# A change to a kernel

A Trainium2 kernel in raw Bass. Each change is traced through the code before it is run; then its result is given, and at the end why.

## The inputs

From the reference program:

~~~python
kernel_name = 'mk_xattn_ffn_d2_seqx_r4_8605e3'
~~~

The reference program's inputs, by name, type and shape:

~~~text
x: float32 [4, 512, 512]
ctx_1024: float32 [4, 64, 256]
mask_BxS2_bf1: bool [4, 64]
L0_xattn_Wq: float32 [512, 2048]
L0_xattn_Wk: float32 [256, 1024]
L0_xattn_Wv: float32 [256, 1024]
L0_xattn_Wo: float32 [2048, 512]
L0_ffn_gate_weight: float32 [8, 512]
L0_ffn_gate_up_weights: float32 [8, 704, 512]
L0_ffn_down_weights: float32 [8, 512, 352]
L0_ffn_shared_gate_up: float32 [1408, 512]
L0_ffn_shared_down: float32 [512, 704]
L1_xattn_Wq: float32 [512, 2048]
L1_xattn_Wk: float32 [256, 2048]
L1_xattn_Wv: float32 [256, 2048]
L1_xattn_Wo: float32 [2048, 512]
L1_xattn_gq: float32 [128]
L1_xattn_gk: float32 [128]
L1_ffn_gate_w: float32 [8, 512]
L1_ffn_w1: float32 [8, 352, 512]
L1_ffn_w2: float32 [8, 352, 512]
L1_ffn_w3: float32 [8, 512, 352]
L1_ffn_sw1: float32 [704, 512]
L1_ffn_sw2: float32 [704, 512]
L1_ffn_sw3: float32 [512, 704]
~~~

## The kernel

This version passes the check below. Parts that the changes do not touch are left out, as marked.

~~~python
from contextlib import ExitStack
import concourse.bass as bass
from concourse import mybir
ALU = mybir.AluOpType
ACT = mybir.ActivationFunctionType
F32 = mybir.dt.float32
F32R = mybir.dt.float32r
I32 = mybir.dt.int32
U8 = mybir.dt.uint8
AX = mybir.AxisListType.X
P = 128
B, T, D = 4, 512, 512
KC = D // P
NT = B * T // P
# ... lines 15 to 23 left out
E, F = 8, 352
NJ = 2
FC = -(-F // P)
LAP = FC * P - F
MAX_BLOCKS = (2 * NT * P + E * (P - 1)) // P
# ... lines 29 to 34 left out
def after(eng, sem, value):
    if not isinstance(value, int) or value > 0:
        eng.wait_ge(sem, value)
class Chain:
    def __init__(self, eng, sem):
        self.eng, self.sem, self.n = eng, sem, 0
    def __call__(self, ins):
        self.n += 1
        ins.then_inc(self.sem, 1)
        self.eng.wait_ge(self.sem, self.n)
def names(ctx, nc, tag):
    def sb(name, shape, dt=F32):
        return ctx.enter_context(nc.sbuf_tensor(f"{tag}_{name}", shape, dt))
    def ps(name, shape, dt=F32):
        return ctx.enter_context(nc.psum_tensor(f"{tag}_{name}", shape, dt))
    sems = []
    def sem(name):
        sems.append(nc.alloc_semaphore(f"{tag}_{name}"))
        return sems[-1]
# ... lines 54 to 64 left out
SBUF_END = 229344
PREP_AT = SBUF_END - 4 * E * KC * 2 * F
def load_group(sp, first, ctx_t, wk, wv, s_group):
    cols = first[1].shape[2]
    sp.dma_start(first[0][:], ctx_t.rearrange("(c p) n -> p c n", p=P)).then_inc(s_group[0], 16)
    for to, of in zip(first[1:], (wk, wv)):
        sp.dma_start(to[:], of.rearrange("(c p) n -> p c n", p=P)[:, :, 0:cols]).then_inc(s_group[1], 16)
def prep(nc, tag, kv_heads, ctx_t, wk, wv, wq_t, wo, gq, gk, mask, a_d, v_d, early, gk_pair, first, s_group,
# ... lines 73 to 77 left out
    with ExitStack() as ctx:
        sb, ps, sem = names(ctx, nc, tag)
# ... lines 80 to 135 left out
        def _(sp):
# ... lines 137 to 147 left out
            for par in range(2):
                sp.sem_inc(s_vstored[par], STORES)
# ... lines 150 to 153 left out
            def step(g, par, i, last):
                if last >= 3:
                    sp.wait_ge(s_vproj, g + 2)
                    load_kv(g + 3, 1 - par)
                for half in range(2):
                    heads = slice(half * HG // 2, (half + 1) * HG // 2)
                    sp.wait_ge(s_vcopy, HG * g + heads.stop + 1)
                    if kept is not None:
                        sp.dma_start(kept[1][S:P, (g * HG + heads.start) // 2], v_st[0:S, par, 0, heads.start + 1]
                                     ).then_inc(s_vstored[par], 16)
                    for b in STORED:
                        sp.dma_start(v_d[b, bass.ds(g * HG + heads.start, HG // 2)].rearrange("h s n -> s h n"),
                                     v_st[(b % 2) * S:(b % 2 + 1) * S, par, b // 2, heads]).then_inc(
                                         s_vstored[par], 16)
                if last >= 2:
                    sp.wait_ge(s_aunit, HG * (g + 1))
                    sp.wait_ge(s_vunit, HG * (g + 1))
                    load_qo(g + 2, par)
# ... lines 172 to 175 left out
        def _(pe):
# ... lines 177 to 217 left out
            def step(g, par, i, last):
                if last:
                    project(g + 1, 1 - par, i + par)
                pe.wait_ge(s_wqo[par], 32 * (i + 1))
                pe.wait_ge(s_v, g + 2)
                units(g, par, range(1))
                if last:
                    key_sums(g + 1)
                units(g, par, range(1, HG))
# ... lines 227 to 230 left out
        def _(act):
            act.sem_inc(s_acopy, 1)
            for par in range(2):
                act.sem_inc(s_astored[par], A_STORES)
# ... lines 235 to 260 left out
            def step(g, par, i, last):
                if last:
                    squares(g + 1)
                act.wait_ge(s_astored[par], A_STORES * (i + 1))
                a_copies(g, par, range(1))
                if last:
                    roots(g + 1)
                a_copies(g, par, range(1, HG // 2))
                stores(g, par, 0)
                a_copies(g, par, range(HG // 2, HG))
                stores(g, par, 1)
# ... lines 272 to 279 left out
        def _(dve):
            dve.sem_inc(s_vcopy, 1)
            dve.sem_inc(s_k, GK)
            dve.sem_inc(s_v, 1)
# ... lines 284 to 292 left out
            if normed:
                dve.sem_inc(s_rs, 1)
                dve.tensor_tensor(g_sb[:], gq_sb[:], gk_sb[:], ALU.mult).then_inc(s_g, 1)
            def projected(g, par):
                dve.wait_ge(s_kproj, g + 1)
                if normed:
                    dve.tensor_scalar(kT[:, par], k_ps[:, :, 0:BS], g_sb[:, 0:1], None, ALU.mult).then_inc(s_sq, 1)
# ... lines 300 to 303 left out
            def normalise(g, par, heads):
                if normed:
                    dve.wait_ge(s_root, g + 1)
                    for h in heads:
                        dve.reciprocal(krs[:, h], krs[:, h]).then_inc(s_rec, 1)
                        dve.wait_ge(s_rec, GK * g + h + 1)
                        dve.tensor_tensor(kT[:, par, h], kT[:, par, h], krs[:, h], ALU.mult).then_inc(s_k, 1)
                    if GK - 1 in heads:
                        dve.wait_ge(s_k, GK * (g + 2))
                        dve.sem_inc(s_rs, 1)
            def v_copies(g, par, some):
                for u in some:
# ... lines 316 to 319 left out
                    dve.tensor_tensor(v_st[:, par, :, u, :], unit_ps[:, 0, :].rearrange("p (a n) -> p a n", a=2),
                                      maskcol[:].unsqueeze(2).to_broadcast([P, 2, D]), ALU.mult).then_inc(s_vcopy, 1)
            def step(g, par, i, last):
                if last:
                    projected(g + 1, 1 - par)
                dve.wait_ge(s_vstored[par], STORES * (i + 1))
                v_copies(g, par, range(2))
                if last:
                    normalise(g + 1, 1 - par, range(GK // 2))
                v_copies(g, par, range(2, 3))
                if last:
                    normalise(g + 1, 1 - par, range(GK // 2, GK))
                v_copies(g, par, range(3, HG))
# ... lines 333 to 347 left out
def moments(dve, sem, count, x, stats, mv, carrier):
# ... lines 349 to 353 left out
    dve.tensor_scalar(mv[:, 1:2], mv[:, 1:2], EPS, None, ALU.add).then_inc(sem, 1)
def tiles(eng, step, unrolled=False):
# ... lines 356 to 367 left out
def attend(nc, tag, x, s_x, a_raw, v_raw, s_wqraw, x_in, x_out, xn_out, a_d, v_d, mask, ident, s_ident, y2,
           zero_rows=None, kept=False, ahead=None):
    normed = s_wqraw is not None
    with ExitStack() as ctx:
        sb, ps, sem = names(ctx, nc, tag)
# ... lines 373 to 444 left out
        s_sum = sem("sum")
# ... lines 446 to 451 left out
        s_y = sem("y")
        s_store = sem("store")
# ... lines 454 to 470 left out
        def _(sp):
# ... lines 472 to 479 left out
            sp.sem_inc(s_keep, 16)
            sp.sem_inc(s_store, 16)
# ... lines 482 to 488 left out
            if kept:
                for i in range(PARTS):
                    sp.sem_inc(s_araw[i], 16)
                    sp.sem_inc(s_vraw[i], 16)
            ahead(sp)
            def step(t, j, b, left):
                if left >= 4 and not (isinstance(t, int) and t == 0):
                    sp.dma_start(x[:, (j + 3) % TB], x_in[bass.ds((t + 3) * P, P), :]).then_inc(
                        s_x[(j + 3) % TB], 16)
                if normed and j == 1 and left >= 4:
                    for half in range(2):
                        sp.wait_ge(s_alo[half], 2 * (b + 1))
                    load_a(b + 1)
                    for half in range(2):
                        sp.wait_ge(s_vlo[half], 2 * (b + 1))
                    load_v(b + 1)
                if not normed and (t == 0 or j == 2):
                    nxt = b + 1 if t == 0 else b + 2
                    if nxt < B:
                        for half in range(2):
                            sp.wait_ge(s_alo[half], 2 * nxt)
                        load_a(nxt)
                if not normed and j == 0 and b + 1 < B:
                    for half in range(2):
                        sp.wait_ge(s_vlo[half], 2 * (b + 1))
                    load_v(b + 1)
                if zero_rows is not None and left >= TB:
                    sp.wait_ge(s_zero, 1)
                    sp.dma_start(zero_rows[bass.ds(t * ZERO_BLOCKS * P, ZERO_BLOCKS * P), :].rearrange(
                        "(n p) d -> p n d", p=P), zeros[:].unsqueeze(1).to_broadcast([P, ZERO_BLOCKS, D + NOTES])
                                 ).then_inc(s_zeroed, 16)
                sp.wait_ge(s_y, t + 2)
                sp.dma_start(x_out[bass.ds(t * P, P), :], y).then_inc(s_store, 16)
                sp.wait_ge(s_xn2, t + 1)
                sp.dma_start(xn_out[bass.ds(t * P, P), :], xn2).then_inc(s_keep, 16)
            tiles(sp, step, not normed)
            sp.wait_ge(s_store, 16 * (NT + 1))
            sp.wait_ge(s_keep, 16 * (NT + 1))
            if zero_rows is not None:
                sp.wait_ge(s_zeroed, 16 * (MAX_BLOCKS // ZERO_BLOCKS))
        @block.tensor
        def _(pe):
# ... lines 531 to 569 left out
            def outputs(t, j, b):
                pe.wait_ge(s_plo, t + 2)
                pe.wait_ge(s_y, t + 1)
# ... lines 573 to 579 left out
            def step(t, j, b, left):
                jn, bn = (j + 1) % TB, b + (j + 1) // TB
                if left >= 2:
                    if normed:
                        queries(t + 1, jn)
                    scores(t + 1, jn, bn, 0)
                prob_transposes(t)
                if left >= 2:
                    scores(t + 1, jn, bn, 1)
                if left >= 3:
                    transposes(t + 2)
                outputs(t, j, b)
# ... lines 592 to 602 left out
        def _(act):
# ... lines 604 to 641 left out
            def step(t, j, b, left):
                if normed and left >= 2:
                    if j == TB - 1:
                        query_squares(t + 1, lambda i: split_a(b + 1, i))
                    elif j == 0:
                        query_squares(t + 1, lambda i: split_v(b, i))
                    else:
                        query_squares(t + 1)
                split_p(t)
                if left >= 3:
                    split_x(t + 2, (j + 2) % TB)
                if left >= 2:
                    exps(t + 1)
                if not normed and b + 1 < B:
                    for i in (j % 2, j % 2 + 2):
                        (split_a if j < 2 else split_v)(b + 1, i)
            if normed:
                act.sem_inc(s_qsq, 2)
# ... lines 660 to 679 left out
        def _(dve):
# ... lines 681 to 683 left out
            def norm_end(t, j):
                dve.wait_ge(s_rstd, t + 2)
                after(dve, s_xt, t)
                dve.tensor_scalar(xn[:], x[:, j, :], mv[:, 0:1], rstd[:, 0:1], ALU.subtract, ALU.mult).then_inc(
# ... lines 688 to 692 left out
            def query_sums(t, between=None):
                for n in range(NQG):
# ... lines 695 to 697 left out
                    dve.tensor_reduce(ssq[:, 4 * n:4 * n + 4], qsq[:].rearrange("p (h d) -> p h d", d=DH), AX,
                                      ALU.add).then_inc(s_qsum, 1)
# ... lines 700 to 703 left out
                dve.tensor_scalar(rq[:], ssq[:], DH * EPS, None, ALU.add).then_inc(s_rq, 1)
# ... lines 705 to 719 left out
            def sums(t):
                dve.wait_ge(s_exp, t + 1)
                dve.tensor_reduce(total[:], p_sb[:], AX, ALU.add).then_inc(s_sum, 1)
# ... lines 723 to 728 left out
            def add_output(t, j):
                dve.wait_ge(s_o, t + 2)
                dve.wait_ge(s_store, 16 * (t + 1))
                dve.tensor_tensor(y, x[:, j, :], o_ps[:], ALU.add).then_inc(s_y, 1)
            def result_norm(t):
                dve.wait_ge(s_y, t + 2)
# ... lines 735 to 737 left out
                dve.tensor_scalar(xn2, y, mv2[:, 0:1], rstd2[:, 0:1], ALU.subtract, ALU.mult).then_inc(
                    s_xn2, 1)
            def step(t, j, b, left):
                if normed and left >= 2:
                    if j == TB - 1:
                        query_sums(t + 1, lambda i: split_a(b + 1, i))
                    elif j == 0:
                        query_sums(t + 1, lambda i: split_v(b, i))
                    else:
                        query_sums(t + 1)
                split_p(t)
                if left >= 2:
                    shift(t + 1)
                if left >= 3:
                    split_x(t + 2, (j + 2) % TB)
                if left >= 4:
                    norm_start(t + 3, (j + 3) % TB, b + (j + 3) // TB)
                if left >= 2:
                    sums(t + 1)
                if left >= 4:
                    norm_end(t + 3, (j + 3) % TB)
                add_output(t, j)
                result_norm(t)
                if not normed and b + 1 < B:
                    (split_a if j < 2 else split_v)(b + 1, j % 2)
            for s in (s_xlo, s_sub, s_pt, s_plo, s_o, s_y):
                dve.sem_inc(s, 1)
            norm_start(0, 0, 0)
            norm_end(0, 0)
            if normed:
                dve.sem_inc(s_qsum, 1)
            if mask is not None:
# ... lines 770 to 775 left out
                dve.tensor_scalar(z_flat[0:1, 0:BS], maskf, -MASKED, MASKED, ALU.mult, ALU.add).then_inc(s_bias, 1)
# ... lines 777 to 802 left out
            tiles(dve, step, not normed)
        @block.gpsimd
        def _(pool):
            def power_half(t):
                pool.wait_ge(s_ln, 3 * (t + 1))
                after(pool, s_xn, t)
# ... lines 809 to 812 left out
            def scale_scores(t):
                pool.wait_ge(s_rqp, t + 1)
                pool.wait_ge(s_sub, t + 2)
                pool.tensor_tensor(z[:], z[:], rq[:].unsqueeze(2).to_broadcast([P, H, S]), ALU.mult).then_inc(s_zq, 1)
            def normalise(t):
                pool.wait_ge(s_rec, t + 1)
                pool.tensor_tensor(p_sb[:], p_sb[:], recip[:].unsqueeze(2).to_broadcast([P, H, S]),
                                   ALU.mult).then_inc(s_prob, 1)
# ... lines 821 to 833 left out
            def step(t, j, b, left):
                if left >= 2 and normed:
                    if j == TB - 1:
                        split_a(b + 1)
                    elif j == 0:
                        split_v(b)
                if left >= 2:
                    if normed:
                        query_factors(t + 1)
                        scale_scores(t + 1)
                    if left >= 4:
                        power_half(t + 3)
                    normalise(t + 1)
                result_power(t)
                if not normed and b + 1 < B:
                    (split_a if j < 2 else split_v)(b + 1, (j % 2 + 2,))
# ... lines 850 to 867 left out
            if normed:
                scale_scores(0)
            normalise(0)
            if zero_rows is not None:
# ... lines 872 to 884 stand in the diff
NOTE_BLOCKS = MAX_BLOCKS // 3
def first_step(v):
    return 0 if v == 0 else STEP_F if v == 1 else STEP_E + v - 2
def fresh(n):
    if n == 0:
# ... lines 890 to 907 stand in the diff
        slot = sb("slot", [P, 2, NT], I32)
        notes = sb("notes", [P, NT, NOTES])
        blank = sb("blank", [P, NOTE_BLOCKS, NOTES])
        sorted_notes = sb("sorted_notes", [P, MAX_BLOCKS, NOTES])
        block_code = sb("block_code", [P, MAX_BLOCKS])
        row_weight = sb("row_weight", [P, MAX_BLOCKS])
        row_token = sb("row_token", [P, MAX_BLOCKS], I32)
        block_expert = sb("block_expert", [1, MAX_BLOCKS], I32)
# ... lines 916 to 919 left out
        d_hi = sb("d_hi", [P, FC, D], F32R)
        d_lo = sb("d_lo", [P, FC, D], F32R)
        src = sb("src", [P, 2, D])
        res = sb("res", [P, 2, D])
# ... lines 924 to 927 left out
        hT = sb("hT", [P, FC, P], F32R)
        hT_lo = sb("hT_lo", [P, FC, P], F32R)
        staged = sb("staged", [P, STAGED, D + NOTES])
        rank_code = sb("rank_code", [P, E])
        block_start = sb("block_start", [P, MAX_BLOCKS])
# ... lines 933 to 937 left out
        w_gu = ctx.enter_context(nc.sbuf_tensor(f"{tag}_w_gu", [P, E, KC, 2 * F], F32, side="right"))
        w_d = sb("w_d", [P, E, FC, D])
        ones = staged[:, 0, 0:P]
        earlier = staged[:, 1, 0:P]
        scratch = w_gu[:, SECOND_SLOT].rearrange("p c n -> p (c n)")
# ... lines 943 to 961 left out
        chosen = temporary(2, NT, E)
# ... lines 963 to 970 left out
        past = temporary(MAX_BLOCKS, E)
        expert_f = temporary(MAX_BLOCKS)
        xt_ps = ps("xt_ps", [P, KC, P])
        gu_ps = ps("gu_ps", [P, 2, 2, 512])
        ht_ps = ps("ht_ps", [P, FC + 1, P])
        y_ps = ps("y_ps", [P, 2, D])
        rank_ps = ht_ps[:, FC, :]
        count_ps = gu_ps[:, RANK_STEP % 2, 0, F + GL + 4:F + GL + 4 + E]
        s_src = [sem(f"src{i}") for i in range(2)]
        s_res = [sem(f"res{i}") for i in range(2)]
        s_store = [sem(f"store{i}") for i in range(2)]
        s_staged = [sem(f"staged{i}") for i in range(STAGED)]
        s_scatter = [sem(f"scatter{i}") for i in range(STAGED)]
        s_noted = sem("noted")
        s_blank = sem("blank")
        s_reset = sem("reset")
# ... lines 987 to 992 stand in the diff
        s_experts = sem("experts")
        s_lap = sem("lap")
        s_const = sem("const")
        s_gatehi = sem("gatehi")
# ... lines 997 to 1001 left out
        s_gulo = [sem(f"gulo{i}") for i in range(2)]
        s_gu_used = sem("gu_used")
        s_dhi = sem("dhi")
        s_dlo = sem("dlo")
# ... lines 1006 to 1012 left out
        s_y = sem("y")
        s_ye = sem("ye")
        s_step = sem("step")
# ... lines 1016 to 1021 left out
        s_blocks = sem("blocks")
        block = ctx.enter_context(nc.Block())
        full = (FC - 1) * P
        def row_tile(a, m):
            return a[m * P:(m + 1) * P, :]
        def raw_gu(e, c):
            if isinstance(e, int) and e == FIRST_SLOT and c > 0:
                return raw[:, c - 1].rearrange("p (k n) -> p k n", k=2)
            if isinstance(e, int):
                return w_gu[:, e, c].rearrange("p (k n) -> p k n", k=2)
            return w_gu[:, bass.ds(e, 1), c].rearrange("p e (k n) -> p (e k) n", k=2)
        def raw_d(e, j):
            if isinstance(e, int):
# ... lines 1035 to 1041 stand in the diff
            for m in range(NT - STAGED, NT):
                eng.wait_ge(*scattered(m))
        def load_down(eng, e, s, w):
            eng.dma_start(w_d[:, e, 0:FC - 1], dn[w, 0:full].rearrange("(j p) n -> p j n", p=P)).then_inc(s, 16)
            eng.dma_start(w_d[LAP:P, e, FC - 1], dn[w, full:F]).then_inc(s, 16)
        class Expert:
            def __init__(self, eng):
                self.eng, self.known = eng, {}
# ... lines 1050 to 1055 stand in the diff
                        self.eng.wait_ge(s_blocks, 1)
                    self.known = {k: self.eng.value_load(block_expert[0:1, k:k + 1], min_val=k // NT,
                                                         max_val=E - 1)}
                return self.known[k]
        def weights_loaded(eng, v, what):
            if v == 0 and what == "d":
                eng.wait_ge(s_lap, 1)
                eng.wait_ge(s_rawd, 32)
            elif v == 1 and what == 0:
                eng.wait_ge(s_lap, 2)
# ... lines 1066 to 1071 stand in the diff
        def _(sp):
            def load_rows(n):
                sp.dma_start(src[:, n % 2], row_tile(xn_d, tile_at(n))).then_inc(s_src[n % 2], 16)
            def load_residual(n):
                m = tile_at(n)
                if n >= STEP_F:
                    sp.wait_ge(s_store[m % 2], 16 * (m // 2 + 1))
                sp.dma_start(res[:, n % 2], row_tile(x_in if n < STEP_F else x_mid, m)).then_inc(s_res[n % 2], 16)
            def load_expert(e):
                sp.dma_start(w_gu[:, e], gu[e]).then_inc(s_experts, 16)
                load_down(sp, e, s_experts, e)
            def load_staged(m):
# ... lines 1084 to 1086 left out
                sp.dma_start(staged[:, i, 0:D], row_tile(xn_d, m)).then_inc(s_staged[i], 16)
# ... lines 1088 to 1090 left out
            def weights(n):
                if n == 0:
                    sp.dma_start(w_gu[:, SECOND_SLOT], gu[E + 1]).then_inc(s_second, 16)
                    load_down(sp, SECOND_SLOT, s_second, E + 1)
                if 2 <= n < 14 and n % 2 == 0:
                    load_expert(n // 2 - 1)
                if n == 14:
                    sp.wait_ge(s_gulo[0], 2)
                    sp.wait_ge(s_gulo[1], 2)
                    sp.wait_ge(s_dlo, FC)
                    load_expert(FIRST_SLOT)
            def step(n):
                if n == 1:
                    sp.wait_ge(s_const, 6)
                    for m in range(STAGED):
                        load_staged(m)
# ... lines 1107 to 1113 stand in the diff
                for m in STAGE_AT.get(n, ()):
                    load_staged(m)
                if RESET_STEP <= n < RESET_STEP + 3:
                    after(sp, s_blank, 2)
                    sp.dma_start(block_notes(n - RESET_STEP), blank[:]).then_inc(s_reset, 16)
                if n == RESET_STEP:
                    sp.dma_start(row_tile(x_out, NT), row_tile(x_in, 0)).then_inc(s_spare, 16)
                for k in NOTES_AT.get(n, ()):
                    all_scattered(sp)
                    sp.dma_start(sorted_notes[:, k * NOTE_BLOCKS:(k + 1) * NOTE_BLOCKS], block_notes(k)).then_inc(
                        s_notes, 16)
            load_rows(0)
            load_rows(1)
            sp.dma_start(w_gu[:, FIRST_SLOT, 0], gu[E][:, 0]).then_inc(s_rawgu, 16)
            load_down(sp, FIRST_SLOT, s_rawd, E)
            for n in range(2):
# ... lines 1130 to 1141 stand in the diff
                pe.wait_ge(s_src[m % 2], 16 * (m // 2 + 1))
                after(pe, s_xT, m)
                after(pe, s_xTl, m)
                for c in range(KC):
                    mm = pe.transpose(xt_ps[:, c, :], src[:, m % 2, c * P:(c + 1) * P], ident[:])
                mm.then_inc(s_xt, 1)
            def gate_up(n, chunks):
                v = fresh(n)
                if 0 in chunks or n == 0:
                    pe.wait_ge(s_xTl, n + 1)
                    after(pe, s_gate, n - 1)
                    after(pe, s_h, n - 1)
# ... lines 1154 to 1156 left out
                for c in chunks:
                    if v is not None:
                        pe.wait_ge(s_gulo[c % 2], 2 * v + (START_ORDER.index(c) // 2 if n == 0 else c // 2) + 1)
                    first, last = (START_ORDER[0], START_ORDER[-1]) if n == 0 else (0, KC - 1)
                    for k in range(2):
                        mm = matmul3(pe, gu_ps[:, n % 2, k, 0:width], xT[:, n % 2, c, :], xT_lo[:, n % 2, c, :],
                                     gu_hi[:, c, k, 0:width], gu_lo[:, c, k, 0:width], c == first, c == last)
# ... lines 1164 to 1170 left out
            def hidden_transposes(n):
                pe.wait_ge(s_h, n + 1)
                after(pe, s_hT, n)
                after(pe, s_hTl, n)
                for j in range(FC):
                    f0 = min(j * P, F - P)
                    mm = pe.transpose(ht_ps[:, j, :], hidden[:, f0:f0 + P], ident[:])
                if n == RANK_STEP:
# ... lines 1179 to 1181 left out
            def down(n):
# ... lines 1183 to 1187 left out
                for j in range(FC):
                    if v is not None:
                        pe.wait_ge(s_dlo, FC * v + j + 1)
                    mm = matmul3(pe, y_ps[:, n % 2, :], hT[:, j, :], hT_lo[:, j, :], d_hi[:, j, :], d_lo[:, j, :],
                                 j == 0, j == FC - 1)
# ... lines 1193 to 1197 left out
            for n in range(STEPS):
                if n == RANK_STEP + 1:
                    pe.wait_ge(s_ranked, 1)
                if n + 1 < STEPS:
                    gate_up(n + 1, range(1))
                hidden_transposes(n)
                if n + 2 < STEPS:
                    transposes(n + 2)
                if n + 1 < STEPS:
# ... lines 1207 to 1209 left out
        def _(act):
            expert = Expert(act)
            def rows_copy(m):
                act.wait_ge(s_xt, m + 1)
                after(act, s_gu_used, KC * (m - 1))
                act.activation(xT[:, m % 2], xt_ps[:], ACT.Copy).then_inc(s_xT, 1)
            def load_rows(n):
                act.wait_ge(s_xt, n - 1)
                if routed(n):
                    all_scattered(act)
                    rows = row_tile(sorted_d, n - STEP_E)[:, 0:D]
                else:
# ... lines 1222 to 1228 stand in the diff
                    act.dma_start(w_gu[:, SECOND_SLOT, half], gu[SECOND_SLOT][:, half]).then_inc(s_experts, 16)
                if late == 2:
                    act.wait_ge(s_dlo, 2 * FC)
                    load_down(act, SECOND_SLOT, s_experts, SECOND_SLOT)
# ... lines 1233 to 1241 left out
            def d_high(v):
                weights_loaded(act, v, "d")
                for j in range(FC):
                    if v > 0:
                        act.wait_ge(s_d_used, FC * (first_step(v) - 1) + j + 1)
# ... lines 1247 to 1251 left out
            def silu(n):
                act.wait_ge(s_gu_used, KC * (n + 1))
                after(act, s_h, n)
                act.activation(act_gate[:], gu_ps[:, n % 2, 0, 0:F], ACT.Silu).then_inc(s_gate, 1)
            def hidden_copy(n):
                act.wait_ge(s_ht, n + 1)
                after(act, s_d_used, FC * n)
                act.activation(hT[:], ht_ps[:, 0:FC], ACT.Copy).then_inc(s_hT, 1)
            def exponentials():
                act.wait_ge(s_shift, 1)
                act.activation(probs, left, ACT.Exp).then_inc(s_exp, 1)
                act.activation(weight[:], weight[:], ACT.Exp).then_inc(s_exp, 1)
            def rows_result(n):
# ... lines 1265 to 1273 stand in the diff
            for c in START_ORDER[:3]:
                gu_high(0, c)
            rows_copy(0)
            load_rows(2)
# ... lines 1278 to 1284 left out
            for n in range(STEPS):
                v_gu, v_d = fresh(n + 2), fresh(n + 1)
                if v_gu is not None:
                    gu_high(v_gu, 0)
                hidden_copy(n)
                if v_gu is not None:
                    gu_high(v_gu, 1)
                if n + 2 < STEPS:
                    rows_copy(n + 2)
                if n + 4 < STEPS:
                    load_rows(n + 4)
                last_expert(n)
                if v_gu is not None:
# ... lines 1298 to 1300 left out
                if n + 1 < STEPS:
                    silu(n + 1)
                if n == RANK_STEP + 1:
                    exponentials()
                if v_gu is not None:
                    gu_high(v_gu, 3)
                if v_d is not None:
                    d_high(v_d)
                if routed(n):
                    rows_result(n)
        @block.vector
        def _(dve):
            expert = Expert(dve)
            chain = Chain(dve, s_step)
# ... lines 1315 to 1322 left out
            def gu_low(v, c):
                e = expert(v)
                dve.wait_ge(s_guhi, KC * v + (START_ORDER.index(c) if v == 0 else c) + 1)
                dve.tensor_tensor(gu_lo[:, c, :, 0:F], raw_gu(e, c), gu_hi[:, c, :, 0:F].bitcast(F32),
                                  ALU.subtract).then_inc(s_gulo[1], 1)
            def d_low(v):
                e = expert(v)
                for j in range(FC):
                    dve.wait_ge(s_dhi, FC * v + j + 1)
                    dve.tensor_tensor(d_lo[:, j], raw_d(e, j), d_hi[:, j].bitcast(F32), ALU.subtract).then_inc(
                        s_dlo, 1)
            def product(n):
                dve.wait_ge(s_gate, n + 1)
                after(dve, s_ht, n)
                dve.tensor_tensor(hidden[:], act_gate[:], gu_ps[:, n % 2, 1, 0:F], ALU.mult).then_inc(s_h, 1)
            def hidden_low(n):
                dve.wait_ge(s_hT, n + 1)
                dve.tensor_tensor(hT_lo[:], ht_ps[:, 0:FC], hT[:].bitcast(F32), ALU.subtract).then_inc(s_hTl, 1)
# ... lines 1341 to 1343 left out
            def choose(k, scores):
                chain(dve.tensor_reduce(peak[:, k], scores, AX, ALU.max))
                chain(dve.tensor_tensor(equal, scores, over_experts(peak[:, k]), ALU.is_equal))
                chain(dve.tensor_tensor(equal, equal, codes, ALU.mult))
                chain(dve.tensor_reduce(best[k], equal, AX, ALU.max))
                chain(dve.tensor_tensor(chosen[:, k], codes, over_experts(best[k]), ALU.is_equal))
            def route_first():
                dve.wait_ge(s_logits, NT)
                dve.wait_ge(s_const, 6)
                dve.wait_ge(s_gulo[0], 4)
                dve.wait_ge(s_gulo[1], 4)
                choose(0, logits[:])
            def route_second():
                chain(dve.scalar_tensor_tensor(left, chosen[:, 0], REMOVED, logits[:], ALU.mult, ALU.add))
                chain(dve.memset(sums[0][:, 0:HALO], 0.0))
                chain(dve.memset(sums[1][:, 0:HALO], 0.0))
            def route_third():
                choose(1, left)
                chain(dve.tensor_tensor(sums[0][:, HALO:], chosen[:, 0], chosen[:, 1], ALU.add))
            def route_sums():
                for i in range(4):
# ... lines 1365 to 1367 left out
                    chain(dve.tensor_tensor(b[:, HALO:], a[:, HALO:], a[:, HALO - (1 << i):HALO + NT - (1 << i)],
                                            ALU.add))
                dve.tensor_copy(before_r[:], sums[0][:, HALO - 1:]).then_inc(s_either, 1)
            def route_counts():
# ... lines 1372 to 1375 left out
                chain(dve.tensor_scalar(count_i[:], count_ps, float(P - 1), None, ALU.add))
                dve.sem_inc(s_ranked, 1)
                chain(dve.tensor_scalar(count_i[:], count_i[:], ~(P - 1) & 0xffff, None, ALU.bitwise_and))
                chain(dve.tensor_copy(ends[0][:, GL:], count_i[:]))
                for i, d in enumerate((1, 2, 4)):
                    a, b = ends[i], ends[i + 1]
                    chain(dve.tensor_tensor(b[:, GL:], a[:, GL:], a[:, GL - d:GL + E - d], ALU.add))
                    if i == 0:
                        dve.tensor_copy(count, ends[0][:, GL:])
            def route_slots():
                chain(dve.tensor_tensor(rest, ends[3][:, GL:], count, ALU.subtract))
                chain(dve.tensor_tensor(row, ranks, rest.unsqueeze(1).to_broadcast([P, NT, E]), ALU.add))
                for k in range(2):
                    chain(dve.tensor_tensor(equal, row, chosen[:, k], ALU.mult))
                    chain(dve.tensor_reduce(slot_f[:, k], equal, AX, ALU.add))
                dve.tensor_copy(slot[:], slot_f).then_inc(s_slot, 1)
            def route_blocks():
                chain(dve.tensor_tensor(past, ends[3][:, GL:].unsqueeze(1).to_broadcast([P, MAX_BLOCKS, E]),
                                        block_start[:].unsqueeze(2).to_broadcast([P, MAX_BLOCKS, E]), ALU.is_le))
                chain(dve.tensor_reduce(expert_f, past, AX, ALU.add))
                chain(dve.tensor_scalar(expert_f, expert_f, float(E - 1), None, ALU.min))
                dve.tensor_copy(block_expert[:], expert_f[0:1])
                dve.tensor_scalar(block_code[:], expert_f, -1.0, float(E), ALU.mult, ALU.add)
# ... lines 1399 to 1401 left out
            def route_weights():
                dve.wait_ge(s_exp, 2)
                chain(dve.tensor_reduce(denom, probs, AX, ALU.add))
                chain(dve.reciprocal(denom, denom))
                dve.tensor_tensor(notes[:, :, 1], weight[:, 0], denom, ALU.mult)
# ... lines 1407 to 1425 stand in the diff
            gu_low(0, 3)
            rows_low(0)
            rows_low(1)
            product(0)
            d_low(0)
            for n in range(STEPS):
                v_gu, v_d = fresh(n + 2), fresh(n + 1)
                hidden_low(n)
                if v_gu is not None:
                    gu_low(v_gu, 1)
                if n + 2 < STEPS:
# ... lines 1437 to 1441 left out
                if n == RANK_STEP:
                    route_counts()
                if n + 1 < STEPS:
                    product(n + 1)
                if v_gu is not None:
                    gu_low(v_gu, 3)
                if v_d is not None:
# ... lines 1449 to 1451 left out
                if n == NT:
                    route_sums()
                if n == RANK_STEP:
                    route_slots()
# ... lines 1456 to 1465 stand in the diff
            def gu_low(v):
                e = expert(v)
                for c in (2, 0) if v == 0 else (0, 2):
                    pool.wait_ge(s_guhi, KC * v + (START_ORDER.index(c) if v == 0 else c) + 1)
                    pool.tensor_tensor(gu_lo[:, c, :, 0:F], raw_gu(e, c), gu_hi[:, c, :, 0:F].bitcast(F32),
                                       ALU.subtract).then_inc(s_gulo[0], 1)
            gu_low(0)
            pool.memset(w_d[0:LAP, FIRST_SLOT, FC - 1, :], 0.0).then_inc(s_lap, 1)
            pool.iota(rank_code[:], [[-1, E]], base=E, channel_multiplier=0,
                      allow_small_or_imprecise_dtypes=True).then_inc(s_const, 1)
            pool.iota(block_start[:], [[P, MAX_BLOCKS]], base=0, channel_multiplier=0,
# ... lines 1477 to 1484 left out
            pool.memset(w_d[0:LAP, 0:SECOND_SLOT, FC - 1, :], 0.0)
            pool.memset(w_d[0:LAP, SECOND_SLOT, FC - 1, :], 0.0).then_inc(s_lap, 1)
# ... lines 1487 to 1492 left out
            gu_low(1)
            pool.wait_ge(s_slot, 1)
            pool.wait_ge(s_blocks, 1)
            pool.wait_ge(s_reset, 48)
            for m in range(NT):
# ... lines 1498 to 1501 left out
                for k in range(2):
                    pool.indirect_dma_start(out=sorted_d, out_offset=bass.IndirectOffsetOnAxis(
                        ap=slot[:, k, m:m + 1], axis=0), in_=staged[:, i], in_offset=None).then_inc(
                            s_scatter[i], 16)
            def add_rows(k):
                pool.wait_ge(s_ye, k + 1)
                after(pool, s_add, 16 * k)
# ... lines 1509 to 1527 stand in the diff
    x = ins["x"].rearrange("b t d -> (b t) d")
    sorted_d = dram("sorted_rows", (MAX_BLOCKS * P, D + NOTES))
    a_d = dram("a", (B, P, KC * HS))
    v_d = dram("v", (B, H, S, D))
    x1, x2, x4, x5 = (dram(f"x{i}", (B * T, D)) for i in (1, 2, 4, 5))
    x3 = dram("x3", (B * T + P, D))
    xn_d = dram("xn", (B * T, D))
    with ExitStack() as whole:
        sb, ps, sem = names(whole, nc, "all")
        ident = sb("ident", [P, P])
# ... lines 1538 to 1543 stand in the diff
        for layer in range(2):
            shapes = [[P, CC, BS]] + 2 * [[P, CC, HG * DH * (layer + 1) // 2]]
            at = PREP_AT
            first.append([])
            for name, shape in zip(("ctx", "wk", "wv"), shapes):
                first[-1].append(nc.alloc_sbuf_tensor_at(f"p{layer}_{name}0", shape, F32, offset=at))
                at += 4 * shape[1] * shape[2]
            s_group.append([sem(f"ctx{layer}"), sem(f"wkv{layer}"), sem(f"small{layer}"), s_gk])
        for layer, x_in, x_att, x_mid, x_out in ((0, x, x1, x2, x3), (1, x3, x4, x5, out)):
            w = lambda name: ins[f"{name}{layer}"]
            mask, wq = (ins["mask"], None) if layer == 0 else (None, ins["wq1"])
            s_x = [sem(f"x{layer}_{i}") for i in range(TB)]
            with ExitStack() as ctx:
                gate_sb = ctx.enter_context(nc.sbuf_tensor(f"m{layer}_gate", [P, KC, E], F32))
                raw = nc.alloc_sbuf_tensor_at(f"m{layer}_first", [P, KC - 1, 2 * F], F32, offset=SBUF_END - 4 * (KC - 1) * 2 * F)
                s_gatew, s_first = sem(f"gatew{layer}"), sem(f"first{layer}")
                with ExitStack() as attention:
                    a_raw = attention.enter_context(nc.sbuf_tensor(f"a_raw{layer}", [P, KC * HS], F32))
                    v_raw = attention.enter_context(nc.sbuf_tensor(f"v_raw{layer}", [P, NQ * D], F32))
                    s_wqraw = [sem(f"wqraw{i}") for i in range(PARTS)] if wq is not None else None
# ... lines 1564 to 1570 stand in the diff
                            for n in range(PARTS):
                                sp.dma_start(wq_staged(a_raw, v_raw, n), wq.rearrange("(c p) n -> p c n", p=P)[
                                    :, :, n * 512:(n + 1) * 512]).then_inc(s_wqraw[n], 16)
                        if layer == 0:
                            sp.dma_start(ident[:], ins["ident"]).then_inc(s_ident, 16)
                    prep(nc, f"p{layer}", 8 * (layer + 1), ins["ctx_t"], w("wk"), w("wv"), w("wq_t"), w("wo"), ins["gq"], ins["gk"],
                         mask, a_d, v_d, early, gk_pair, first[layer], s_group[layer], layer == 1,
                         kept=None if layer else (a_raw[:].rearrange("p (c n) -> p c n", c=KC),
                                                  v_raw[:].rearrange("p (q n) -> p q n", q=NQ)))
                    attention.enter_context(nc.sbuf_tensor(f"t{layer}_room", [P, KC - 1, 2 * F], F32, side="right"))
                    def ahead(sp):
                        sp.dma_start(gate_sb[:], w("gate_t").rearrange("(c p) e -> p c e", p=P)).then_inc(s_gatew, 16)
                        sp.dma_start(raw[:], w("gu")[E][:, 1:KC]).then_inc(s_first, 16)
                    attend(nc, f"t{layer}", tiles_x, s_x, a_raw, v_raw, s_wqraw, x_in,
                           x_att, xn_d, a_d, v_d, mask, ident, s_ident, y,
# ... lines 1586 to 1592 stand in the diff
    import concourse.bacc as bacc
    from concourse.bass_utils import run_bass_kernel_spmd as run
    a = {k: np.asarray(v) for k, v in inputs.items()}
    def chunks(w):
        return np.swapaxes(w.reshape(w.shape[:-2] + (KC, P, w.shape[-1])), -3, -2)
    def gate_up(experts, shared_gate, shared_up):
        halves = np.concatenate([shared_gate.reshape(NJ, F, D), shared_up.reshape(NJ, F, D)], axis=1)
        return chunks(np.swapaxes(np.concatenate([experts, halves], axis=0), 1, 2))
    def down(experts, shared):
        return np.concatenate([np.swapaxes(experts, 1, 2), shared.T.reshape(NJ, F, D)], axis=0)
    sgu = a["L0_ffn_shared_gate_up"]
    data = {
# ... lines 1605 to 1613 left out
        "gu1": gate_up(np.concatenate([a["L1_ffn_w1"], a["L1_ffn_w2"]], axis=1), a["L1_ffn_sw1"], a["L1_ffn_sw2"]),
# ... lines 1615 to 1625 left out
~~~

## The check

Each version is built for the chip and then run in the instruction-level simulator with its race detector on. The run must end, and the outputs must be finite and agree with the reference within bounds. A version can fail by a data race, a semaphore race, a deadlock, NaN or inf, wrong values, a read of memory that it has not written, or a refusal by the build. The simulator fills memory that was never written with NaN and refuses most reads of bytes that still belong to an earlier tile. The race detector takes semaphore waits and drains, with what follows from them, as order. Queue order serves between TensorE's matmuls and transposes, except in the row-tile case below; on another engine it does not order a compute instruction's write after an earlier compute instruction's read, whatever the distance. It also counts as data races, when nothing orders them, two engines on one PSUM bank and 32-partition quadrant, reads included; two matmuls from different row tiles of one tiling mode into one bank and quadrant; and two Pool instructions in which different Q7 cores both read or both write the same 16 partitions, the cores being counted from each operand's start partition. A wait on an engine's compute instruction covers its earlier compute instructions. Most reads of SBUF or PSUM bytes last written under another tensor's name are refused, padding included.

## Change 1, to the kernel above

~~~diff
--- before.py
+++ after.py
@@ -872,13 +872,16 @@
                 pool.memset(zeros[:], 0.0).then_inc(s_zero, 1)
             tiles(pool, step, not normed)
 STEP_F = NT
-STEP_E = 2 * NT
-STEPS = STEP_E + MAX_BLOCKS
+LATE = 1
+STEP_E = 2 * NT - LATE
+STEP_L = STEP_E + MAX_BLOCKS
+STEPS = STEP_L + LATE
 RANK_STEP = NT + 1
 GL = E // 2
-LAST_V = MAX_BLOCKS + 1
+LAST_V = MAX_BLOCKS + 2
 REMOVED = -(2.0 ** 120)
 FIRST_SLOT, SECOND_SLOT = E - 1, E - 2
+LAST_SLOT = 1
 START_ORDER = (1, 2, 3, 0)
 STAGED = 3
 NOTES = 4
@@ -890,18 +893,20 @@
         return 0
     if n == STEP_F:
         return 1
-    return n - STEP_E + 2 if STEP_E <= n < STEPS else None
+    return n - STEP_E + 2 if STEP_E <= n <= STEP_L else None
 def routed(n):
-    return STEP_E <= n < STEPS
+    return STEP_E <= n < STEP_L
 def tile_at(n):
-    return n % NT
+    return n % NT if n < STEP_E else n - STEP_L + NT - LATE
+def stores_of(n):
+    return sum(m % 2 == n % 2 and not routed(m) for m in range(n + 1))
 STAGE_AT = {RANK_STEP + 2: (3, 4), RANK_STEP + 3: (5, 6, 7), RANK_STEP + 4: (8, 9), RANK_STEP + 5: (10, 11, 12),
             RANK_STEP + 6: (13, 14), RANK_STEP + 7: (15,)}
 RESET_STEP = 4
 NOTES_AT = {RANK_STEP + 9: (0,), RANK_STEP + 10: (1, 2)}
 assert NOTE_BLOCKS * 3 == MAX_BLOCKS
 def feed_forward(nc, tag, x_in, x_mid, x_out, xn_d, gate_t, sorted_d, gu, dn, ident, s_ident, y, s_add, gate_sb, s_gatew,
-                 s_first, raw, ahead):
+                 s_first, raw, s_out, ahead):
     with ExitStack() as ctx:
         sb, ps, sem = names(ctx, nc, tag)
         weight = sb("weight", [P, 2, NT])
@@ -987,6 +992,7 @@
         s_notes = sem("notes")
         s_weights = sem("weights")
         s_spare = sem("spare")
+        s_last = sem("last")
         s_rawgu = sem("rawgu")
         s_rawd = sem("rawd")
         s_second = sem("second")
@@ -1035,7 +1041,9 @@
                 return w_d[:, e, j]
             return w_d[:, bass.ds(e, 1), j].rearrange("p e n -> p (e n)")
         def result_done(n):
-            return (s_y, n + 1) if n < STEP_E else (s_ye, n - STEP_E + 1)
+            if n < STEP_E:
+                return s_y, n + 1
+            return (s_ye, n - STEP_E + 1) if n < STEP_L else (s_y, STEP_E + n - STEP_L + 1)
         def scattered(m):
             return s_scatter[m % STAGED], 32 * (m // STAGED + 1)
         def all_scattered(eng):
@@ -1050,6 +1058,8 @@
             def __call__(self, v):
                 if v < 2:
                     return (FIRST_SLOT, SECOND_SLOT)[v]
+                if v == LAST_V:
+                    return LAST_SLOT
                 k = v - 2
                 if k not in self.known:
                     if not self.known:
@@ -1066,6 +1076,8 @@
                 eng.wait_ge(s_second, 48)
             elif v == 2 and what == 0:
                 eng.wait_ge(s_experts, 48 * E + 16)
+            elif v == LAST_V and what == 0:
+                eng.wait_ge(s_last, 48)
             elif v == 0:
                 eng.wait_ge(s_rawgu if what == 0 else s_first, 16)
         @block.sync
@@ -1107,7 +1119,7 @@
                 weights(n)
                 if n < STEP_E:
                     sp.wait_ge(s_y, n + 1)
-                    sp.dma_start(row_tile(x_mid if n < STEP_F else x_out, tile_at(n)), y[:, n % 2]).then_inc(
+                    sp.dma_start(row_tile(x_mid if n < NT - LATE else x_out, tile_at(n)), y[:, n % 2]).then_inc(
                         s_store[n % 2], 16)
                 if n + 2 < STEP_E:
                     load_residual(n + 2)
@@ -1130,12 +1142,22 @@
                 load_residual(n)
             for n in range(STEP_E):
                 step(n)
-            for par in range(2):
-                sp.wait_ge(s_store[par], 16 * NT)
             if ahead is not None:
                 for i in range(2):
                     sp.wait_ge(s_gulo[i], 2 * (NT + 2))
                 ahead(sp)
+            for i in range(2):
+                sp.wait_ge(s_gulo[i], 2 * (2 * NT + 2))
+            sp.dma_start(w_gu[:, LAST_SLOT], gu[E + 1]).then_inc(s_last, 16)
+            sp.wait_ge(s_dlo, FC * (2 * NT + 2))
+            load_down(sp, LAST_SLOT, s_last, E + 1)
+            sp.wait_ge(s_add, 16 * MAX_BLOCKS)
+            par, m = STEP_L % 2, tile_at(STEP_L)
+            sp.dma_start(res[:, par], row_tile(x_out, m)).then_inc(s_res[par], 16)
+            sp.wait_ge(s_y, STEP_E + 1)
+            sp.dma_start(row_tile(x_out, m), y[:, par]).then_inc(s_out, 16)
+            if ahead is None:
+                sp.wait_ge(s_out, 16)
         @block.tensor
         def _(pe):
             def transposes(m):
@@ -1222,7 +1244,7 @@
                     rows = row_tile(xn_d, tile_at(n))
                 act.dma_start(src[:, n % 2], rows).then_inc(s_src[n % 2], 16)
             def last_expert(n):
-                late = n - RANK_STEP - 3
+                late = n - RANK_STEP - 9
                 if late in (0, 1):
                     half = slice(late * KC // 2, (late + 1) * KC // 2)
                     act.wait_ge(s_blocks, 1)
@@ -1265,9 +1287,9 @@
                 act.wait_ge(s_d_used, FC * (n + 1))
                 k = n - STEP_E
                 if k == 0:
-                    act.wait_ge(s_weights, 1)
+                    act.wait_ge(s_weights, 6)
                 if k < 2:
-                    act.wait_ge(s_store[n % 2], 16 * NT)
+                    act.wait_ge(s_store[n % 2], 16 * stores_of(n - 2))
                 after(act, s_add, 16 * (k - 1))
                 act.activation(y[:, n % 2], y_ps[:, n % 2], ACT.Copy, scale=row_weight[:, k:k + 1]).then_inc(s_ye, 1)
             gate_high()
@@ -1407,19 +1429,10 @@
                 dve.wait_ge(s_blank, 3)
                 chain(dve.tensor_tensor(notes[:, :, 2], weight[:, 1], denom, ALU.mult))
                 dve.sem_inc(s_blocks, 1)
-            def row_weights():
-                dve.wait_ge(s_notes, 48)
-                chain(dve.tensor_tensor(row_weight[:], sorted_notes[:, :, 0], block_code[:], ALU.is_equal))
-                chain(dve.tensor_tensor(row_weight[:], row_weight[:], sorted_notes[:, :, 1], ALU.mult))
-                chain(dve.tensor_tensor(block_code[:], sorted_notes[:, :, 0], block_code[:], ALU.not_equal))
-                chain(dve.tensor_tensor(block_code[:], block_code[:], sorted_notes[:, :, 2], ALU.mult))
-                chain(dve.tensor_tensor(row_weight[:], row_weight[:], block_code[:], ALU.add))
-                chain(dve.tensor_copy(row_token[:], sorted_notes[:, :, 3]))
-                dve.sem_inc(s_weights, 1)
             def result(n):
-                dve.wait_ge(s_res[n % 2], 16 * (n // 2 + 1))
+                dve.wait_ge(s_res[n % 2], 16 * stores_of(n))
                 dve.wait_ge(s_d_used, FC * (n + 1))
-                after(dve, s_store[n % 2], 16 * (n // 2))
+                after(dve, s_store[n % 2], 16 * (stores_of(n) - 1))
                 dve.tensor_tensor(y[:, n % 2], res[:, n % 2], y_ps[:, n % 2], ALU.add).then_inc(s_y, 1)
             gate_low()
             gu_low(0, 1)
@@ -1456,10 +1469,8 @@
                 if n == RANK_STEP + 1:
                     route_blocks()
                     route_weights()
-                if n < STEP_E:
+                if not routed(n):
                     result(n)
-                if n == STEP_E - 3:
-                    row_weights()
         @block.gpsimd
         def _(pool):
             expert = Expert(pool)
@@ -1509,19 +1520,28 @@
                 pool.indirect_dma_start(out=x_out, out_offset=bass.IndirectOffsetOnAxis(
                     ap=row_token[:, k:k + 1], axis=0), in_=y[:, k % 2], in_offset=None, compute_op=ALU.add).then_inc(
                         s_add, 16)
-            for k in range(MAX_BLOCKS):
+            def row_weights():
+                step = Chain(pool, s_weights)
+                pool.wait_ge(s_notes, 48)
+                pool.wait_ge(s_blocks, 1)
+                step(pool.tensor_tensor(row_weight[:], sorted_notes[:, :, 0], block_code[:], ALU.is_equal))
+                step(pool.tensor_tensor(row_weight[:], row_weight[:], sorted_notes[:, :, 1], ALU.mult))
+                step(pool.tensor_tensor(block_code[:], sorted_notes[:, :, 0], block_code[:], ALU.not_equal))
+                step(pool.tensor_tensor(block_code[:], block_code[:], sorted_notes[:, :, 2], ALU.mult))
+                step(pool.tensor_tensor(row_weight[:], row_weight[:], block_code[:], ALU.add))
+                step(pool.tensor_copy(row_token[:], sorted_notes[:, :, 3]))
+            for k in range(MAX_BLOCKS + LATE):
+                gu_low(k + 2)
+                if k == 0:
+                    row_weights()
                 if k == 3:
-                    pool.wait_ge(s_weights, 1)
                     pool.wait_ge(s_spare, 16)
-                    for par in range(2):
-                        pool.wait_ge(s_store[par], 16 * NT)
-                gu_low(k + 2)
+                    for n in (STEP_E - 2, STEP_E - 1):
+                        pool.wait_ge(s_store[n % 2], 16 * stores_of(n))
                 if k >= 3:
                     add_rows(k - 3)
-            for k in range(MAX_BLOCKS - 3, MAX_BLOCKS):
+            for k in range(MAX_BLOCKS + LATE - 3, MAX_BLOCKS):
                 add_rows(k)
-            if ahead is None:
-                pool.wait_ge(s_add, 16 * MAX_BLOCKS)
 def program(nc, ins, out):
     def dram(name, shape):
         return nc.dram_tensor(name, shape, F32, kind="Internal").ap()
@@ -1538,6 +1558,7 @@
         s_ident = sem("ident")
         y = sb("y", [P, 2, D])
         s_add = [sem(f"add{i}") for i in range(2)]
+        s_out = [sem(f"out{i}") for i in range(2)]
         gk_pair = [sb("gq", [P, 1]), sb("gk", [P, 1])]
         s_gk = sem("gk")
         first, s_group = [], []
@@ -1564,7 +1585,7 @@
                     tiles_x = attention.enter_context(nc.sbuf_tensor(f"x{layer}_tiles", [P, TB, D], F32))
                     def early(sp):
                         if layer == 1:
-                            sp.wait_ge(s_add[0], 16 * MAX_BLOCKS)
+                            sp.wait_ge(s_out[0], 16)
                         for t in range(TB):
                             sp.dma_start(tiles_x[:, t], x_in[t * P:(t + 1) * P, :]).then_inc(s_x[t], 16)
                         if wq is not None:
@@ -1586,7 +1607,7 @@
                            zero_rows=sorted_d if layer == 0 else None, kept=layer == 0, ahead=ahead)
                 feed_forward(nc, f"m{layer}", x_att, x_mid, x_out, xn_d, w("gate_t"), sorted_d,
                              w("gu"), w("dn"), ident, s_ident, y, s_add[layer], gate_sb, s_gatew,
-                             s_first, raw, None if layer else lambda sp: load_group(
+                             s_first, raw, s_out[layer], None if layer else lambda sp: load_group(
                                  sp, first[1], ins["ctx_t"], ins["wk1"], ins["wv1"], s_group[1]))
 def kernel(**inputs):
     import numpy as np
~~~

### Trace

1. Hunks in order.
 - Constants: MAX_BLOCKS = (2·16·128 + 8·127)//128 = 39. So STEP_E = 31, STEP_L = 70, STEPS = 71, LAST_V = 41, LAST_SLOT = 1.
 - `fresh`, `routed`, `tile_at`, `stores_of`: step numbering and per-parity store counts.
 - `s_last`, `s_out`: new semaphores.
 - `result_done`, `Expert`, `weights_loaded`: handling of step 70 and v = 41.
 - SP: the store target switches at n = 15. The tail loads shared half 1 into slot 1, reloads `res`, and stores tile 15 last.
 - ACT: `last_expert` moves to steps 26 to 28; `rows_result` gets new waits (`s_weights` 6, `stores_of`).
 - DVE: `row_weights` is removed; `result` gets new counts and runs on every step that is not routed.
 - Pool: `row_weights` is added, the block loop runs 40 trips, and its closing `s_add` wait is removed.
 - Program: `s_out` is created and passed; `early` waits on it.

2. Numbering. `fresh(31)` = 2, `fresh(69)` = 40, `fresh(70)` = 41 = LAST_V. Steps 16 to 30 carry tiles 0 to 14 of the second shared half. `tile_at(70)` = 70 − 70 + 16 − 1 = 15. The schedule covers each tile twice and each block once.

3. Residual path. Step 15 stores to x_out, since `n < NT - LATE` is 15 < 15, false. Steps 0 to 14 store to x_mid and are reloaded by steps 16 to 30 under `s_store[m % 2] >= 16 * (m // 2 + 1)`. For m = 14 that is 128, reached by the eight even stores 0 to 14. Tile 15 of x_out therefore holds residual plus half 0, and step 70 adds half 1 to it.

4. Counts. `stores_of(29)` = 15, `stores_of(30)` = 16, `stores_of(70)` = 17. SP loads `res[:, 0]` on even n from 0 to 30 (16 loads) plus the tail load, so the wait 16·17 = 272 is met. The store wait at 70 is 16·16 = 256, met by sixteen even stores; the last store goes to `s_out`. At n = 31 ACT waits `s_store[1] >= 240`, and odd n from 1 to 29 give exactly 15 stores. These balance.

5. Is slot 1 still needed when SP overwrites it? The wait is `s_gulo >= 2 * 34` = 68 on both halves, so v up to 33 (block 31) is converted. From block 32 on, `min_val=k // NT` is 2, and an expert has at most 16 padded blocks, so expert 1 is finished. w_d waits `s_dlo >= FC * 34` likewise. `s_last` gets 16 + 32 = 48, matching `weights_loaded`. The pad rows of w_d in slot 1 are zeroed by `pool.memset(w_d[0:LAP, 0:SECOND_SLOT, FC - 1, :], 0.0)`.

6. `row_weights` on Pool. It waits `s_notes` 48 and `s_blocks` 1. The DVE raises `s_blocks` after a chained instruction that follows the `block_code` write, so that read is covered. Each operation is SBUF only and chained, six increments in all, and ACT waits for 6. The removed DVE version raised `s_weights` once; the visible consumers now use 6 or Pool's own chain. Pool reaches it after `gu_low(2)`, whose `s_guhi` arrives at ACT iteration 29, before ACT blocks at step 31. No cycle appears.

7. The y buffers with STEP_E odd. ACT writes `act.activation(y[:, n % 2], y_ps[:, n % 2], ...)` with `k = n - STEP_E`. Pool reads `in_=y[:, k % 2]`. Formerly STEP_E = 32 made both parities equal. Now n = 31 + k.
 - k = 0: ACT writes y[:, 1]; Pool's add 0 reads y[:, 0].
 - k = 1: ACT writes y[:, 0]; add 1 reads y[:, 1].
 - k = 38: n = 69, ACT writes y[:, 1]; add 38 reads y[:, 0].
 Every add reads the other half. No printed line swaps it back: the `in_=` line stands unchanged in the diff's context.

8. Is there an order between add 0's read of y[:, 0] and ACT's write of y[:, 0] at k = 1? The add waits `s_ye >= 1`, `s_spare`, and the stores of steps 29 and 30. ACT at k = 1 waits `s_store[0] >= 256` and `after(act, s_add, 16 * (k - 1))`, which is zero and emits nothing. Could an indirect wait order them? Pool reaches add 0 after `gu_low(5)`, which needs `s_guhi` of chunks 0 and 2 for v = 5. ACT raises these in iteration n = 32 (`fresh(34)` = 5), before `rows_result(32)` at that iteration's end, so the write is not covered. In the other direction, the printed waits in ACT iteration 32 do not need add 0. The write and the DMA read are unordered.

9. The next pair repeats it. ACT at k = 2 (n = 33) writes y[:, 1] after `s_add >= 16`, so after add 0 only. Add 1 reads y[:, 1] after `s_ye >= 2` and `s_add >= 16`. Neither waits for the other. Depending on timing, the add sees the wrong block's rows or the residual result of step 30, so values would be wrong as well, though finite.

10. Remaining places. At step 70 the DVE writes y[:, 0] after `s_res[0]` 272, which follows SP's `s_add >= 16 * MAX_BLOCKS`; all adds are over, so that write is ordered. The final reload of x_out tile 15 is behind the same wait. Layer 1's `early` waits `s_out[0]`, which follows those adds. With `ahead` None, SP waits `s_out` itself. Pool's last loop covers k = 37 and 38 after trips 3 to 39 did 0 to 36: 39 adds, matching 16·39.

11. Forecast. The counts, slot reuse and tail order hold, and the printed lines show no build refusal or cyclic wait. The odd STEP_E breaks the y parity between ACT and the scatter-add. Its first symptom is an unordered SBUF access to y[:, 0] between ACT's block 1 write and add 0's DMA read. Wrong sums would follow, but the race detector should speak first, during layer 0's routed steps.

Verdict before the run: it fails with a data race (chance of passing: 4 in 100).

### Result

The version was refused by the build.

~~~text
AssertionError: tensor_tensor on nc.gpsimd: is_equal with in0 dt.float32, in1 dt.float32 and out dt.float32 has no Pool-engine datapath: with a floating-point out the Pool engine runs only pow, or add, subtract and mult on floating-point inputs (neuron-cc: NCC_IBIR766 "the Pool engine only supports pow/add/subtract/mult for float TensorTensor", or NCC_IXCG966 / NCC_IXCG083 when in0 is a 32- or 64-bit integer); use nc.vector.tensor_tensor
  line 1608, in program: feed_forward(nc, f"m{layer}", x_att, x_mid, x_out, xn_d, w("gate_t"), sorted_d,
  line 1474, in feed_forward: @block.gpsimd
  line 1536, in _: row_weights()
  line 1527, in row_weights: step(pool.tensor_tensor(row_weight[:], sorted_notes[:, :, 0], block_code[:], ALU.is_equal))
~~~

## Trying a fix

The message refuses `is_equal` on `nc.gpsimd`: with a floating-point output, Pool runs only pow, or add, subtract and mult on floating-point inputs. Change 1 moved `row_weights` there; line 1527 is its first operation. Its third, `not_equal`, has the same slip. Both comparisons must run on DVE after the notes and before Pool's arithmetic. Iteration `STEP_E - 3`, the old place, suits: SP issues the last notes in step 27, before DVE's wait in 28. Two chained increments there and four on Pool still give ACT's count of 6. The chain also orders the `block_code` overwrite after its earlier read. Trace steps 7 to 9 name a second fault: `STEP_E` is 31, so ACT writes `y[:, (31 + k) % 2]` while Pool reads `y[:, k % 2]`. The add needs the shifted parity.

~~~diff
--- before.py
+++ after.py
@@ -1430,4 +1430,9 @@
                 chain(dve.tensor_tensor(notes[:, :, 2], weight[:, 1], denom, ALU.mult))
                 dve.sem_inc(s_blocks, 1)
+            def compare_notes():
+                compare = Chain(dve, s_weights)
+                dve.wait_ge(s_notes, 48)
+                compare(dve.tensor_tensor(row_weight[:], sorted_notes[:, :, 0], block_code[:], ALU.is_equal))
+                compare(dve.tensor_tensor(block_code[:], sorted_notes[:, :, 0], block_code[:], ALU.not_equal))
             def result(n):
                 dve.wait_ge(s_res[n % 2], 16 * stores_of(n))
@@ -1472,4 +1477,6 @@
                 if not routed(n):
                     result(n)
+                if n == STEP_E - 3:
+                    compare_notes()
         @block.gpsimd
         def _(pool):
@@ -1519,13 +1526,13 @@
                 after(pool, s_add, 16 * k)
                 pool.indirect_dma_start(out=x_out, out_offset=bass.IndirectOffsetOnAxis(
-                    ap=row_token[:, k:k + 1], axis=0), in_=y[:, k % 2], in_offset=None, compute_op=ALU.add).then_inc(
+                    ap=row_token[:, k:k + 1], axis=0), in_=y[:, (STEP_E + k) % 2], in_offset=None, compute_op=ALU.add).then_inc(
                         s_add, 16)
             def row_weights():
                 step = Chain(pool, s_weights)
+                step.n = 2
+                pool.wait_ge(s_weights, 2)
                 pool.wait_ge(s_notes, 48)
                 pool.wait_ge(s_blocks, 1)
-                step(pool.tensor_tensor(row_weight[:], sorted_notes[:, :, 0], block_code[:], ALU.is_equal))
                 step(pool.tensor_tensor(row_weight[:], row_weight[:], sorted_notes[:, :, 1], ALU.mult))
-                step(pool.tensor_tensor(block_code[:], sorted_notes[:, :, 0], block_code[:], ALU.not_equal))
                 step(pool.tensor_tensor(block_code[:], block_code[:], sorted_notes[:, :, 2], ALU.mult))
                 step(pool.tensor_tensor(row_weight[:], row_weight[:], block_code[:], ALU.add))
~~~

Pool keeps three float operations and the copy, so the refused comparisons are gone. Its increments begin only after both DVE increments, and ACT still sees six. Each add now reads the half that ACT wrote, and `16 * (k - 1)` protects its reuse. The risks are Pool's float-to-I32 copy, the new tail's left-out waits, and any race that the early refusal hid. The printed counts and dependencies close, so a pass is more likely than not. Chance of passing: 77 in 100.

The patched version passed the check.

The pass confirms that the build accepts the split and that the checker finds no fault in it, the shifted `y` index included. No run tested that index alone, and the patched version was not run on a chip. The patch cures the refusal but gives up part of the move: two comparisons, with their `s_notes` wait, return to DVE. "Both comparisons must run on DVE" is too strong: the message says "use nc.vector.tensor_tensor" and excludes no arithmetic rewrite on Pool. "The old place" holds for the expression `STEP_E - 3` only: before change 1 `STEP_E` was 32 and it named iteration 29; now it names 28, which still follows the iteration whose `s_y` increment SP's step 27 needs.

## Why change 1 failed

The deciding rule comes from the message: a Pool `tensor_tensor` is judged by its ALU operation together with its dtypes. `row_weight`, `sorted_notes` and `block_code` are declared through `sb` without a dtype, so they take its F32 default. Before the change both comparisons ran on `dve`, the engine on which `choose` also uses `ALU.is_equal`. The y parity is a separate defect: the refused version never ran, so no run shows it.

On a chip. The build refuses this version, so no program exists and nothing reaches a chip.

The trace in hindsight. Step 6 went wrong. It cleared the moved function with "Each operation is SBUF only and chained, six increments in all". That tests memory, order and count, and leaves open whether an ALU operation legal on `dve` is legal on `pool`. The Pool `tensor_tensor` calls printed in the kernel before the change use only `ALU.mult` and `ALU.subtract`. That does not prove the rule, but it marks the comparisons as new on this engine and in need of a check.

Step 11 then carried the gap forward with "the printed lines show no build refusal", and ranked a race first although a refusal precedes any run.

Steps 7 to 9 hold on recount against the printed lines, and the patched version changes exactly the index that they name.

To carry over. When elementwise work moves from the Vector engine to Pool, check each ALU operation together with its input and output dtypes against what Pool runs, before checking waits. By this message, `tensor_tensor` comparisons with float inputs and a float output are refused there.
